# A change to a kernel

A Trainium2 kernel in Tile for eight cores. Each change is traced through the code before it is run; then its result is given, and at the end why.

## The inputs

From the reference program:

~~~python
kernel_name = 'mk_decoder_postln_d1_seqx_r8_0e14db'
~~~

The reference program's inputs, by name, type and shape, before any split over the cores:

~~~text
x: bfloat16 [32, 56, 128]
ctx_1024: bfloat16 [32, 1500, 128]
L0_attn_w_attn: bfloat16 [128, 384]
L0_attn_b_attn: bfloat16 [384]
L0_attn_w_proj: bfloat16 [128, 128]
L0_attn_b_proj: bfloat16 [128]
L0_xattn_wq: bfloat16 [128, 128]
L0_xattn_wk: bfloat16 [128, 128]
L0_xattn_wv: bfloat16 [128, 128]
L0_xattn_wo: bfloat16 [128, 128]
L0_xattn_rel_bias: bfloat16 [32, 16]
L0_ffn_w1_w: bfloat16 [512, 128]
L0_ffn_w1_s: bfloat16 [512]
L0_ffn_w2_w: bfloat16 [512, 128]
L0_ffn_w2_s: bfloat16 [512]
L0_ffn_h1_w: bfloat16 [512, 512]
L0_ffn_h1_s: bfloat16 [512]
L0_ffn_h2_w: bfloat16 [512, 512]
L0_ffn_h2_s: bfloat16 [512]
L0_ffn_w3_w: bfloat16 [128, 512]
L0_ffn_w3_s: bfloat16 [128]
~~~

## The kernel

This version passes the check below.

~~~python
import ml_dtypes
import numpy as np
import concourse.bass as bass
from concourse import mybir
BF = mybir.dt.bfloat16
F32 = mybir.dt.float32
I32 = mybir.dt.int32
ET = mybir.EngineType
ACTF = mybir.ActivationFunctionType
ALU = mybir.AluOpType
AX = mybir.AxisListType
NB, T, D, S, H = 4, 56, 128, 1500, 16
NT, P = 12, 125
EPS = 1e-5
CORES = ("core_a", "core_b", "hbm")
def input_shard_spec():
    spec = {
        "x": (CORES, None, None),
        "ctx_1024": (CORES, None, None),
    }
    for n in ("w1", "w2", "h1", "h2", "w3"):
        spec[f"L0_ffn_{n}_w"] = (CORES, None)
        spec[f"L0_ffn_{n}_s"] = (CORES,)
    return spec
def _bucket(rp):
    b = 16 if rp > 0 else 0
    a = abs(rp)
    if a < 8:
        return b + a
    return b + 7 + sum(a >= lim for lim in (8, 12, 16, 23, 32, 46, 64, 91))
def _consts():
    c = np.zeros((128, 362), np.float32)
    c[:, 0:128] = np.eye(128)
    for t in range(112):
        for s in range(112):
            if t // 56 != s // 56 or s > t:
                c[t, 128 + s] = -1e12
    for p in range(128):
        c[p, 240 + (p % 64) // 8] = 1.0
        c[p, 248 + (p // 8) % 2] = 1.0
    for k in range(56):
        c[k, 250 + 56 + k] = 1.0
    o = np.zeros((32, 305), np.float32)
    for k in range(305):
        o[_bucket(k - 55), k] = 1.0
    return c.astype(ml_dtypes.bfloat16), o.astype(ml_dtypes.bfloat16)
def _toep(td, j):
    a = td[:, :]
    return bass.AP(tensor=a.tensor, offset=a.offset + P * j, ap=[[1, P], [305, 16], [1, 56]])
def kernel(tc, ins, outs):
    nc = tc.nc
    c1, c2 = _consts()
    cblob = nc.inline_tensor(c1, name="kconsts")
    oblob = nc.inline_tensor(c2, name="konehot")
    with (
        tc.sbuf_pool(name="cst", bufs=1) as cp,
        tc.sbuf_pool(name="wk", bufs=3) as wp,
        tc.manual_schedule(engines={ET.PE, ET.Activation, ET.DVE}),
    ):
        _body(tc, ins, outs, cp, wp, cblob, oblob)
def _body(tc, ins, outs, cp, wp, cblob, oblob):
    nc = tc.nc
    pe, act, dve, pool, sp = nc.tensor, nc.scalar, nc.vector, nc.gpsimd, nc.sync
    x, ctx = ins["x"], ins["ctx_1024"]
    out = outs[0]
    def sb(shape, name, dt=BF):
        return cp.tile(shape, dt, name=name)
    def load(eng, shape, src, name, dt=BF):
        t = cp.tile(shape, dt, name=name)
        eng.dma_start(out=t[:], in_=src)
        return t
    xn = load(sp, [112, 2, 128], x[:, :, :].rearrange("(j i) t c -> (i t) j c", j=2), "xn")
    cst = load(act, [128, 362], cblob[:, :], "cst")
    brow = load(act, [1, 384], ins["L0_attn_b_attn"][:].unsqueeze(0), "brow")
    rel = sb([32, 2, 16], "rel")
    rtab = ins["L0_xattn_rel_bias"]
    batt = load(pool, [128, 1], ins["L0_attn_b_attn"][256:384].unsqueeze(1), "batt")
    wat = load(sp, [128, 384], ins["L0_attn_w_attn"][:, :], "wat")
    wpj = load(act, [128, 128], ins["L0_attn_w_proj"][:, :], "wpj")
    act.preload_act_table_set("natural_log_exp_and_others")
    bprj = load(pool, [1, 128], ins["L0_attn_b_proj"][:].unsqueeze(0), "bprj")
    pool.dma_start(out=rel[:, 0, :], in_=rtab[:, :])
    pool.dma_start(out=rel[:, 1, :], in_=rtab[31:32, :].to_broadcast([32, 16]))
    ident = cst[:, 0:128]
    id112 = cst[0:112, 0:112]
    mask = cst[0:112, 128:240]
    m8 = cst[:, 240:248]
    mpar = cst[:, 248:250]
    shid = cst[0:56, 250:362]
    ctxn = [sb([P, NT, 128], f"ctxn{b}") for b in range(NB)]
    ctxT = [sb([128, NT * P + 4], f"ctxT{b}") for b in range(NB)]
    kT = [sb([128, NT * P + 4], f"kT{b}") for b in range(NB)]
    vaug = [sb([128, NT, 8, 17], f"vaug{b}") for b in range(NB)]
    qbd = [sb([128, 8, 56], f"qbd{b}") for b in range(NB)]
    def load_ctx(b):
        sp.dma_start(out=ctxn[b][:, 0:2, :], in_=ctx[b, 0:250, :].rearrange("(j p) c -> p j c", p=P))
        sp.dma_start(out=ctxn[b][:, 2:12, :], in_=ctx[b, 250:1500, :].rearrange("(p j) c -> p j c", p=P))
    relx = sb([32, 16], "relx")
    tabr = sb([16, 305], "tabr")
    load_ctx(0)
    wkx = load(sp, [128, 128], ins["L0_xattn_wk"][:, :], "wkx")
    wqx = load(sp, [128, 128], ins["L0_xattn_wq"][:, :], "wqx")
    load_ctx(1)
    wvx = load(sp, [128, 128], ins["L0_xattn_wv"][:, :], "wvx")
    oneh = load(act, [32, 305], oblob[:, :], "oneh")
    w1n = load(sp, [64, 128], ins["L0_ffn_w1_w"][:, :], "w1n")
    w2n = load(sp, [64, 128], ins["L0_ffn_w2_w"][:, :], "w2n")
    h1n = load(sp, [64, 512], ins["L0_ffn_h1_w"][:, :], "h1n")
    h2n = load(sp, [64, 512], ins["L0_ffn_h2_w"][:, :], "h2n")
    w3n = load(sp, [16, 512], ins["L0_ffn_w3_w"][:, :], "w3n")
    load_ctx(2)
    won = load(sp, [128, 128], ins["L0_xattn_wo"][:, :], "won")
    load_ctx(3)
    scl = sb([64, 5], "scl")
    for k, nm in enumerate(("w1", "w2", "h1", "h2", "w3")):
        n = 16 if nm == "w3" else 64
        pool.dma_start(out=scl[0:n, k : k + 1], in_=ins[f"L0_ffn_{nm}_s"][:].unsqueeze(1))
    eps = sb([128, 1], "eps", F32)
    warm = sb([128, 128], "warm")
    dve.memset(warm[:], 0.0)
    dve.memset(eps[:], EPS)
    ones1 = sb([1, 112], "ones1")
    dve.memset(ones1[:], 1.0)
    pool.tensor_tensor(rel[:, 0, :], rel[:, 0, :], rel[:, 1, :], ALU.subtract)
    NW = 30
    wts = [sb([P, H, 64], f"wt{i}") for i in range(NW)]
    for b in range(NB):
        pool.memset(ctxT[b][:, NT * P :], 0.0)
        pool.memset(kT[b][:, NT * P :], 0.0)
    for b in range(NB):
        pool.memset(vaug[b][:, :, :, 16:17], 1.0)
    for i in range(NW):
        pool.memset(wts[i][:, :, 56:64], 1.0)
    sclf = sb([64, 5], "sclf", F32)
    pool.tensor_copy(sclf[:, 0:4], scl[:, 0:4])
    pool.tensor_copy(sclf[0:16, 4:5], scl[0:16, 4:5])
    for k, w in enumerate((w1n, w2n, h1n, h2n, w3n)):
        n = 16 if k == 4 else 64
        pool.tensor_scalar(w[:], w[:], sclf[0:n, k : k + 1], 1.0, ALU.mult, ALU.mult)
    wom = sb([128, 2, 128], "wom")
    mparf = sb([128, 2], "mparf", F32)
    pool.tensor_copy(mparf[:], mpar)
    for par in range(2):
        pool.tensor_scalar(wom[:, par, :], won[:], mparf[:, par : par + 1], 1.0, ALU.mult, ALU.mult)
    def wt(shape, name, dt=F32):
        return wp.tile(shape, dt, name=name, tag=name)
    def newton_ops(var, n, tag):
        v, y, a = [wt([112, 1], tag + c)[0:n] for c in "vya"]
        ops = [
            lambda: dve.tensor_scalar(v, var, EPS, None, ALU.add),
            lambda: dve.tensor_scalar(
                y.bitcast(I32), v.bitcast(I32), -0.5, float(0x5F3759DF), ALU.mult, ALU.add
            ),
        ]
        ops += [
            lambda: dve.tensor_tensor(a, y, y, ALU.mult),
            lambda: dve.scalar_tensor_tensor(a, a, -0.5, v, ALU.mult, ALU.mult),
            lambda: dve.scalar_tensor_tensor(y, a, 1.5, y, ALU.add, ALU.mult),
        ] * 2
        return y, ops
    def newton(var, n):
        y, ops = newton_ops(var, n, "nw")
        for f in ops:
            f()
        return y
    def newton_pool(var, n, mean):
        v, y, a = wt([112, 1], "pv_")[0:n], wt([112, 1], "py_")[0:n], wt([112, 1], "pa_")[0:n]
        pool.tensor_scalar(v, var, EPS, 1.0, ALU.add, ALU.mult)
        pool.tensor_scalar(y.bitcast(I32), v.bitcast(I32), -0.5, float(0x5F3759DF), ALU.mult, ALU.add)
        for _ in range(2):
            pool.tensor_tensor(a, y, y, ALU.mult)
            pool.tensor_tensor(a, a, v, ALU.mult)
            pool.tensor_scalar(a, a, -0.5, 1.5, ALU.mult, ALU.add)
            pool.tensor_tensor(y, y, a, ALU.mult)
        return y
    def ln_act(var, n):
        r = wt([112, 1], "lr")[0:n]
        act.activation(r, var, ACTF.Ln, bias=eps[0:n, :])
        act.activation(r, r, ACTF.Exp, scale=-0.5)
        return r
    def stats(src, n):
        st, mv = wt([112, 6], "st"), wt([112, 2], "mv")
        dve.bn_stats(st[0:n], src)
        dve.bn_aggr(mv[0:n], st[0:n])
        return mv
    chp = tc.psum_pool(name="ch", bufs=4)
    flp = tc.psum_pool(name="fl", bufs=4)
    ch_pool, fl_pool = chp.__enter__(), flp.__enter__()
    def ch(shape, dt=F32):
        return ch_pool.tile(shape, dt, name="ch", tag="ch")
    def fl(shape, dt=F32):
        return fl_pool.tile(shape, dt, name="fl", tag="fl")
    x1 = sb([112, 2, 128], "x1")
    x1T = sb([128, 2, 112], "x1T")
    xT = sb([128, 2, 112], "xT")
    rsd = 1.0 / float(np.sqrt(np.float32(128)))
    xb = sb([112, 2, 128], "xb", F32)
    vp = sb([112, 2, 128], "vp")
    wvp = sb([128, 128], "wvp")
    wvT = sb([128, 128], "wvT")
    bvb = sb([128, 112], "bvb")
    eb = sb([P, 2, H, 56], "eb")
    qTs = [sb([128, 112], f"qTs{j}") for j in range(2)]
    kTs = [sb([128, 112], f"kTs{j}") for j in range(2)]
    def x_transpose(j):
        tp = ch([128, 112], BF)
        pe.transpose(tp[:], xn[:, j, :], id112)
        dve.tensor_copy(xT[:, j, :], tp[:])
    def attn_qk(j, mk, on_act):
        if on_act:
            ps = [mk([128, 112])[:] for _ in range(2)]
        else:
            p2 = mk([128, 2, 112])
            ps = [p2[:, 0, :], p2[:, 1, :]]
        for k in range(2):
            pe.matmul(ps[k], lhsT=brow[0:1, k * 128 : k * 128 + 128], rhs=ones1[:], start=True, stop=False)
            pe.matmul(ps[k], lhsT=wat[:, k * 128 : k * 128 + 128], rhs=xT[:, j, :], start=False, stop=True)
        dve.tensor_scalar(qTs[j][:], ps[0], rsd, None, ALU.mult)
        (act.copy if on_act else dve.tensor_copy)(kTs[j][:], ps[1])
    nm = [sb([112, 1], f"nm{j}", F32) for j in range(2)]
    sm = [sb([112, 1], f"sm{j}", F32) for j in range(2)]
    rs = [sb([112, 1], f"rs{j}", F32) for j in range(2)]
    pex = [sb([112, 112], f"pex{j}") for j in range(2)]
    yv = [sb([112, 128], f"yv{j}", F32) for j in range(2)]
    def attn_soft(j, mk):
        sps = mk([112, 112])
        pe.matmul(sps[:], lhsT=id112, rhs=mask, start=True, stop=False)
        pe.matmul(sps[:], lhsT=qTs[j][:], rhs=kTs[j][:], start=False, stop=True)
        dve.tensor_reduce(nm[j][:], sps[:], AX.X, ALU.max, negate=True)
        return sps
    def attn_exp(j, sps):
        act.activation(pex[j][:], sps[:], ACTF.Exp, bias=nm[j][:], accum_out=sm[j][:])
    def attn_pT(j, mk):
        tp = mk([112, 112], BF)
        pe.transpose(tp[:], pex[j][:], id112)
        dve.reciprocal(rs[j][:], sm[j][:])
        pT = sb([112, 112], f"pT{j}")
        dve.tensor_copy(pT[:], tp[:])
        return pT
    def attn_av_mm(j, mk, pT):
        ps = mk([112, 128])
        pe.matmul(ps[:], lhsT=pT[:], rhs=vp[:, j, :], start=True, stop=True)
        return ps
    def attn_av_dve(j, ps):
        dve.scalar_tensor_tensor(yv[j][:], ps[:], rs[j][:], xb[:, j, :], ALU.mult, ALU.add)
        return stats(yv[j][:], 112)
    def attn_x1(j, mk, mv, r):
        dve.tensor_scalar(x1[:, j, :], yv[j][:], mv[:, 0:1], r, ALU.subtract, ALU.mult)
        tp = mk([128, 112], BF)
        pe.transpose(tp[:], x1[:, j, :], id112)
        dve.tensor_copy(x1T[:, j, :], tp[:])
    def ctx_tr(mk, b, r, e, n=4):
        tp = mk([128, 8, 128], BF)
        for i in range(n):
            pe.transpose(tp[:, i, 0:P], ctxn[b][:, r * 4 + i, :], ident[0:P, 0:P])
        e(ctxT[b][:, r * 4 * P : (r * 4 + n) * P].rearrange("p (i s) -> p i s", s=P), tp[:, 0:n, 0:P])
    def k_proj(mk, b, r, e):
        ps = mk([128, 512])
        pe.matmul(ps[:, 0:500], lhsT=wkx[:], rhs=ctxT[b][:, r * 500 : r * 500 + 500], start=True, stop=True)
        e(kT[b][:, r * 500 : r * 500 + 500], ps[:, 0:500])
    def v_proj(mk, b, r):
        ps = mk([128, 4, 128])
        for i in range(4):
            o = (r * 4 + i) * P
            pe.matmul(ps[:, i, :], lhsT=ctxT[b][:, o : o + 128], rhs=wvx[:], start=True, stop=True)
        dve.tensor_copy(vaug[b][:, r * 4 : r * 4 + 4, :, 0:16], ps[:].rearrange("p i (w e) -> p i w e", e=16))
    def q_proj(mk, b):
        ps = mk([128, 56])
        pe.matmul(ps[:], lhsT=wqx[:], rhs=x1T[:, b // 2, (b % 2) * 56 : (b % 2) * 56 + 56], start=True, stop=True)
        dve.tensor_tensor(
            qbd[b][:],
            ps[:].unsqueeze(1).to_broadcast([128, 8, 56]),
            m8.unsqueeze(2).to_broadcast([128, 8, 56]),
            ALU.mult,
        )
    wps = fl([128, 128])
    def warmup(n):
        for _ in range(n):
            pe.matmul(wps[:], lhsT=warm[:], rhs=warm[:], start=True, stop=True)
    warmup(25)
    x_transpose(0)
    dve.tensor_copy(bvb[:], batt[:].to_broadcast([128, 112]))
    warmup(3)
    attn_qk(0, ch, True)
    x_transpose(1)
    tp = fl([128, 128], BF)
    pe.transpose(tp[:], wat[:, 256:384], ident)
    act.copy(wvT[:], tp[:])
    warmup(3)
    sps = attn_soft(0, ch)
    ps = fl([128, 128])
    pe.matmul(ps[:], lhsT=wvT[:], rhs=wpj[:], start=True, stop=True)
    act.copy(wvp[:], ps[:])
    attn_exp(0, sps)
    ctx_tr(fl, 0, 2, dve.tensor_copy)
    ps = fl([112, 2, 128])
    for j in range(2):
        pe.matmul(ps[:, j, :], lhsT=xT[:, j, :], rhs=wvp[:], start=True, stop=True)
    act.copy(vp[:], ps[:])
    xp = ch([112, 2, 128])
    def xbias(j):
        pe.matmul(xp[:, j, :], lhsT=id112, rhs=xn[:, j, :], start=True, stop=False)
        pe.matmul(xp[:, j, :], lhsT=bvb[:], rhs=wpj[:], start=False, stop=False)
        pe.matmul(xp[:, j, :], lhsT=ones1[:], rhs=bprj[:], start=False, stop=True)
    xbias(0)
    pT = attn_pT(0, ch)
    xbias(1)
    act.copy(xb[:], xp[:])
    ctx_tr(fl, 0, 0, act.copy)
    ps_av = attn_av_mm(0, ch, pT)
    ctx_tr(fl, 0, 1, act.copy)
    mv = attn_av_dve(0, ps_av)
    r = ln_act(mv[:, 1:2], 112)
    k_proj(fl, 0, 0, act.copy)
    k_proj(fl, 0, 1, act.copy)
    act.activation(relx[:], rel[:, 0, :], ACTF.Exp)
    act.preload_act_table_set("exp_and_others")
    ctx_tr(fl, 1, 2, dve.tensor_copy)
    attn_x1(0, ch, mv, r)
    ctx_tr(fl, 1, 0, dve.tensor_copy)
    warmup(4)
    q_proj(ch, 0)
    ctx_tr(fl, 1, 1, dve.tensor_copy)
    k_proj(fl, 0, 2, dve.tensor_copy)
    warmup(5)
    flp.__exit__(None, None, None)
    chp.__exit__(None, None, None)
    mspm = tc.psum_pool(name="ms", bufs=2, reuse_waits="tile")
    scpm = tc.psum_pool(name="sc", bufs=3, reuse_waits="tile")
    msp, scp = mspm.__enter__(), scpm.__enter__()
    def ms(shape, dt=F32):
        return msp.tile(shape, dt, name="ms", tag="ms")
    wmine = sb([128, 704], "wmine")
    wall = sb([128, 11, 8, 64], "wall")
    def ffn_weights():
        tp = ms([128, 704], BF)
        pe.transpose(tp[:, 0:64], w1n[:], ident[0:64, 0:64])
        pe.transpose(tp[:, 64:128], w2n[:], ident[0:64, 0:64])
        for q, w in enumerate((h1n, h2n)):
            for k in range(4):
                o = 128 + q * 256 + k * 64
                pe.transpose(tp[:, o : o + 64], w[:, k * 128 : k * 128 + 128], ident[0:64, 0:64])
        for k in range(4):
            o = 640 + k * 16
            pe.transpose(tp[:, o : o + 16], w3n[:, k * 128 : k * 128 + 128], ident[0:16, 0:16])
        dve.tensor_copy(wmine[:], tp[:])
        with tc.collective(replica_groups=[list(range(8))], shared_outs=[wall[:]], sems=1) as cc:
            cc.remote_dma_broadcast_einops(
                wall[:],
                wmine[:].rearrange("p (k f) -> p k f", f=64),
                remote_sem=cc.sems[0],
                repeat="R p k f -> S p k R f",
            )
            cc.wait_inc(cc.sems[0], 16, acquire=[wall[:]])
    def W12(k, m):
        return wall[:, k, 2 * m : 2 * m + 2, :].rearrange("p r f -> p (r f)")
    def HW(q, k, m):
        return wall[:, 2 + q * 4 + k, 2 * m : 2 * m + 2, :].rearrange("p r f -> p (r f)")
    def W3(k):
        return wall[:, 10, :, k * 16 : k * 16 + 16]
    aT = sb([128, 2, 2, 56], "aT")
    aTu = sb([128, 2, 2, 56], "aTu")
    x2U = [sb([112, 128], "x2U0"), sb([56, 128], "x2U1"), sb([56, 128], "x2U2")]
    x2T = [sb([128, 112], "x2T0"), sb([128, 56], "x2T1"), sb([128, 56], "x2T2")]
    recs = sb([128, NB, 8], "recs", F32)
    pvt = {}
    def fin_norm(b):
        o = pvt.pop(b)
        an = sb([128, 8, 16], f"an{b}")
        dve.reciprocal(recs[:, b, :], o[:, :, 16])
        dve.tensor_tensor(an[:], o[:, :, 0:16], recs[:, b, :].unsqueeze(2).to_broadcast([128, 8, 16]), ALU.mult)
        return an
    def fin_tr(b, mk, an):
        tp = mk([128, 2, 64], BF)
        pe.transpose(tp[:].rearrange("p q t -> p (q t)"), an[:].rearrange("p w d -> p (w d)"), ident)
        dst = aTu[:, :, b, :] if b < 2 else aT[:, b - 2, :, :]
        dve.tensor_copy(dst, tp[:, :, 0:56])
    def finish(b, mk):
        fin_tr(b, mk, fin_norm(b))
    def unit_mm(u, mk):
        n = 112 if u == 0 else 56
        y2 = mk([n, 128])
        pe.matmul(
            y2[:],
            lhsT=id112 if u == 0 else ident[0:112, 56 * (u - 1) : 56 * (u - 1) + 56],
            rhs=x1[:, 0 if u == 0 else 1, :],
            start=True,
            stop=False,
        )
        for par in range(2):
            lhsT = aTu[:, par].rearrange("p b t -> p (b t)") if u == 0 else aT[:, u - 1, par, :]
            pe.matmul(y2[:], lhsT=lhsT, rhs=wom[:, par, :], start=False, stop=(par == 1))
        return y2
    def unit_tr(u, mk):
        n = 112 if u == 0 else 56
        tp = mk([128, n], BF)
        pe.transpose(tp[:], x2U[u][:], ident[0:n, 0:n])
        dve.tensor_copy(x2T[u][:], tp[:])
    ustate = {}
    def unit_a(u):
        n = 112 if u == 0 else 56
        y2 = unit_mm(u, ms)
        y2s = sb([n, 128], f"y2s{u}", F32)
        dve.tensor_copy(y2s[:], y2[:])
        mv = stats(y2s[:], n)
        ustate[u] = (y2s, mv, newton_pool(mv[0:n, 1:2], n, None))
    def unit_x(u):
        n = 112 if u == 0 else 56
        y2s, mv, r = ustate[u]
        dve.tensor_scalar(x2U[u][:], y2s[:], mv[0:n, 0:1], r, ALU.subtract, ALU.mult)
    hA1 = sb([128, 4, 112], "hA1")
    def early_w12(p):
        ps = ms([128, 2, 2, 112])
        for k in range(2):
            for m in range(2):
                pe.matmul(ps[:, k, m, :], lhsT=W12(k, 2 * p + m), rhs=x2T[0][:], start=True, stop=True)
        e = wt([128, 2, 112], "e")
        act.activation(e[:], ps[:, 0], ACTF.Tanh, scale=0.5)
        def a():
            dve.scalar_tensor_tensor(e[:], e[:], 1.0, ps[:, 0], ALU.add, ALU.mult)
        def b():
            dve.scalar_tensor_tensor(hA1[:, 2 * p : 2 * p + 2, :], e[:], 0.5, ps[:, 1], ALU.mult, ALU.mult)
        return a, b
    def scores(g, keep):
        b, i = divmod(g, NT)
        ps = [scp.tile([128, 2, 512], F32, name="sc", tag="sc") for _ in range(2)]
        for _ in range(keep):
            pe.matmul(ps[0][:, 0, 0:448], lhsT=ident, rhs=ctxT[0][:, 0:448], start=True, stop=True)
        for k in range(2):
            o = (i + k) * P
            for q in range(2):
                pe.matmul(
                    ps[k][:, q, 0:448],
                    lhsT=kT[b][64 * q : 64 * q + 64, o : o + 128],
                    rhs=qbd[b][64 * q : 64 * q + 64].rearrange("p h t -> p (h t)"),
                    start=True,
                    stop=True,
                )
        for k in range(2):
            act.activation(
                wts[(g + k) % NW][:, :, 0:56].rearrange("p (q h) t -> p q h t", q=2),
                ps[k][0:P, :, 0:448].rearrange("p q (h t) -> p q h t", t=56),
                ACTF.Exp,
            )
    def ebm(b, i):
        w = wts[(b * NT + i) % NW]
        pool.tensor_tensor(w[:, :, 0:56], w[:, :, 0:56], eb[:, i, :, ::-1], ALU.mult)
    def pv(g):
        b, i = divmod(g, NT)
        if i == 2:
            pvt[b] = ms([128, 8, 17])
        w = wts[g % NW]
        for k in range(8):
            pe.matmul(
                pvt[b][:, k, :],
                lhsT=w[:, 2 * k : 2 * k + 2, :].rearrange("p h t -> p (h t)"),
                rhs=vaug[b][0:P, i, k, :],
                start=(i == 2 and k == 0),
                stop=(i == (11 if b == 3 else 1)),
                skip_group_check=True,
            )
    st = {}
    def tab():
        tbp = ms([16, 305])
        pe.matmul(tbp[:], lhsT=relx[:], rhs=oneh[:], start=True, stop=True)
        dve.tensor_copy(tabr[:], tbp[:])
        td = nc.dram_tensor("toep", [16, 305], BF)
        sp.dma_start(out=td[:, :], in_=tabr[:])
        for j in range(2):
            sp.dma_start(out=eb[:, j], in_=_toep(td, j))
    def X2():
        attn_qk(1, ms, False)
    def X3():
        st["s"] = attn_soft(1, ms)
        attn_exp(1, st["s"])
    def X5():
        st["pT"] = attn_pT(1, ms)
    def X6():
        st["mv"] = attn_av_dve(1, attn_av_mm(1, ms, st["pT"]))
        st["r"] = newton_pool(st["mv"][:, 1:2], 112, None)
    def X7():
        attn_x1(1, ms, st["mv"], st["r"])
    def PVs(b, a, c):
        return [lambda g=b * NT + i: pv(g) for i in range(a, c)]
    def Tj(b):
        return [lambda: ctx_tr(ms, b, 0, dve.tensor_copy, 8), lambda: ctx_tr(ms, b, 2, dve.tensor_copy)]
    def Kj(b):
        return [lambda r=r: k_proj(ms, b, r, dve.tensor_copy) for r in range(3)]
    def Vj(b):
        return [lambda r=r: v_proj(ms, b, r) for r in range(3)]
    Qj = [lambda b=b: q_proj(ms, b) for b in range(NB)]
    EB = [[lambda b=b, i=i: ebm(b, i) for i in range(2)] for b in range(NB)]
    FN = [lambda b=b: st.__setitem__(("an", b), fin_norm(b)) for b in range(NB)]
    FT = [lambda b=b: fin_tr(b, ms, st[("an", b)]) for b in range(NB)]
    T1, T2, T3 = Tj(1), Tj(2), Tj(3)
    K1, K2, K3 = Kj(1), Kj(2), Kj(3)
    V0, V1, V2, V3 = Vj(0), Vj(1), Vj(2), Vj(3)
    def PVo(b, *ii):
        return [lambda g=b * NT + i, f=(b, i): pv(g) for i in ii]
    plan = [
        [K1[0], tab],
        [K1[1], X2],
        [K1[2], X3],
        [Qj[1], X5, V0[0]],
        [X6, V0[1], ffn_weights],
        [V0[2], T2[1]],
        [T2[0]] + PVo(0, 2, 3) + EB[0],
        [K2[0]] + PVo(0, 4, 5, 6),
        [K2[1]] + PVo(0, 7, 8, 9) + [X7],
        [K2[2]] + PVo(0, 10, 11, 0, 1),
        [FN[0], Qj[2], FT[0], V1[0]] + EB[1],
        [V1[1], T3[0], T3[1], V1[2]],
        [K3[0]] + PVo(1, 2, 3, 4),
        [K3[1]] + PVo(1, 5, 6, 7) + EB[2],
        [K3[2]] + PVo(1, 8, 9, 10),
        [V2[0]] + PVo(1, 11, 0, 1),
        [FN[1], Qj[3], FT[1], V2[1]],
        [lambda: unit_a(0), V2[2]] + PVo(2, 2, 3),
        [V3[0]] + PVo(2, 4, 5, 6, 7),
        [V3[1], lambda: unit_x(0)] + PVo(2, 8, 9, 10, 11) + EB[3],
        [lambda: unit_tr(0, ms)] + PVo(2, 0, 1) + [FN[2], V3[2]],
        PVo(3, 2, 3, 4, 5),
        [FT[2]] + PVo(3, 6, 7, 8),
        PVo(3, 9, 0, 1, 10),
    ]
    before = {21: lambda: [f() for f in early_w12(0)], 23: lambda: [f() for f in early_w12(1)]}
    for k, jobs in enumerate(plan):
        if k in before:
            before[k]()
        scores(2 * k, 1 if 0 < k < 4 else 0)
        for f in jobs:
            f()
    act.preload_act_table_set("gelu_and_others")
    hB1 = sb([128, 4, 112], "hB1")
    hC = [sb([128, 4, 112], "hC0"), sb([128, 4, 56], "hC1"), sb([128, 4, 56], "hC2")]
    def hid(mk, q, src, n, ms_=range(4), ps=None):
        ps = ps if ps is not None else mk([128, 4, n])
        for m in ms_:
            for k in range(4):
                pe.matmul(ps[:, m, :], lhsT=HW(q, k, m), rhs=src[:, k, :], start=(k == 0), stop=(k == 3))
        return ps
    y21 = unit_mm(1, ms)
    y2s1 = sb([56, 128], "y2s1", F32)
    dve.tensor_copy(y2s1[:], y21[:])
    for f in PVo(3, 11):
        f()
    st1, mv1 = sb([56, 6], "st1", F32), sb([56, 2], "mv1", F32)
    st2, mv2 = sb([56, 6], "st2", F32), sb([56, 2], "mv2", F32)
    r1, n1 = newton_ops(mv1[:, 1:2], 56, "nA")
    r2, n2 = newton_ops(mv2[:, 1:2], 56, "nB")
    o3 = pvt.pop(3)
    an3 = sb([128, 8, 16], "an3")
    dve.reciprocal(recs[:, 3, :], o3[:, :, 16])
    dve.bn_stats(st1[:], y2s1[:])
    dve.tensor_tensor(an3[:], o3[:, :, 0:16], recs[:, 3, :].unsqueeze(2).to_broadcast([128, 8, 16]), ALU.mult)
    dve.bn_aggr(mv1[:], st1[:])
    n1[0]()
    scpm.__exit__(None, None, None)
    tlp = tc.psum_pool(name="tl", bufs=6, reuse_waits="tile")
    tl_pool = tlp.__enter__()
    def tl(shape, dt=F32):
        return tl_pool.tile(shape, dt, name="tl", tag="tl")
    def w12(u):
        uv = [tl([128, 4, 56]) for _ in range(2)]
        for k in range(2):
            for m in range(4):
                pe.matmul(uv[k][:, m, :], lhsT=W12(k, m), rhs=x2T[u][:], start=True, stop=True)
        th = sb([128, 4, 56], f"th{u}", F32)
        act.activation(th[:], uv[0][:], ACTF.Tanh, scale=0.5)
        return uv, th
    def silu(u, uv, th):
        h = sb([128, 4, 56], f"hA_{u}")
        dve.scalar_tensor_tensor(th[:], th[:], 1.0, uv[0][:], ALU.add, ALU.mult)
        dve.scalar_tensor_tensor(h[:], th[:], 0.5, uv[1][:], ALU.mult, ALU.mult)
        return h
    def gelu(src, n, name):
        h = sb([128, 4, n], name)
        act.activation(h[:], src[:], ACTF.Gelu)
        return h
    def w3_out(u):
        n = 112 if u == 0 else 56
        y3 = tl([n, 128])
        pe.matmul(y3[:], lhsT=ident[0:n, 0:n], rhs=x2U[u][:], start=True, stop=False)
        for k in range(4):
            pe.matmul(y3[:], lhsT=hC[u][:, k, :], rhs=W3(k), start=False, stop=(k == 3))
        return y3
    fin = [sb([112, 128], "fin0"), sb([56, 128], "fin1"), sb([56, 128], "fin2")]
    every = [sb([112, 8, 128], "every0"), sb([56, 8, 128], "every1"), sb([56, 8, 128], "every2")]
    outv = out[:, :, :].rearrange("(r q) t c -> q t r c", q=4)
    outv2 = out[:, :, :].rearrange("(r j i) t c -> j (i t) r c", j=2, i=2)
    wz = tl([128, 512])
    def hot(n):
        for _ in range(n):
            pe.matmul(wz[:], lhsT=ident, rhs=ctxT[0][:, 0:512], start=True, stop=True)
    ps = hid(tl, 0, hA1, 112, range(3))
    fin_tr(3, tl, an3)
    hid(tl, 0, hA1, 112, range(3, 4), ps)
    act.activation(hB1[:], ps[:], ACTF.Gelu)
    for f in n1[1:5]:
        f()
    y2 = unit_mm(2, tl)
    dve.bn_stats(st2[:], y2[:])
    n1[5]()
    dve.bn_aggr(mv2[:], st2[:])
    n1[6]()
    n2[0]()
    n1[7]()
    n2[1]()
    dve.tensor_scalar(x2U[1][:], y2s1[:], mv1[:, 0:1], r1, ALU.subtract, ALU.mult)
    for f in n2[2:4]:
        f()
    ps0 = hid(tl, 1, hB1, 112)
    act.activation(hC[0][:], ps0[:], ACTF.Gelu)
    unit_tr(1, tl)
    for f in n2[4:]:
        f()
    uv1, th1 = w12(1)
    hot(2)
    dve.tensor_scalar(x2U[2][:], y2[:], mv2[0:56, 0:1], r2, ALU.subtract, ALU.mult)
    dve.scalar_tensor_tensor(th1[:], th1[:], 1.0, uv1[0][:], ALU.add, ALU.mult)
    y30 = w3_out(0)
    unit_tr(2, tl)
    hA_1 = sb([128, 4, 56], "hA_1")
    dve.scalar_tensor_tensor(hA_1[:], th1[:], 0.5, uv1[1][:], ALU.mult, ALU.mult)
    mv0 = stats(y30[:], 112)
    r0 = newton_pool(mv0[:, 1:2], 112, None)
    uv2, th2 = w12(2)
    hA_2 = silu(2, uv2, th2)
    ps = hid(tl, 0, hA_1, 56)
    hB_1 = gelu(ps, 56, "hB_1")
    hot(1)
    ps = hid(tl, 0, hA_2, 56)
    hB_2 = gelu(ps, 56, "hB_2")
    ps = hid(tl, 1, hB_1, 56)
    ps2 = hid(tl, 1, hB_2, 56)
    act.activation(hC[1][:], ps[:], ACTF.Gelu)
    act.activation(hC[2][:], ps2[:], ACTF.Gelu)
    y31 = w3_out(1)
    act.preload_act_table_set("natural_log_exp_and_others")
    mvf = sb([56, 2, 2], "mvf", F32)
    rf = sb([56, 2], "rf", F32)
    def stats_f(y, k):
        st6 = wt([112, 6], "st")
        dve.bn_stats(st6[0:56], y[:])
        dve.bn_aggr(mvf[:, k, :], st6[0:56])
    with tc.collective(replica_groups=[list(range(8))], shared_outs=[e[:] for e in every], sems=3) as cc:
        def send(u, y, m, r, dst):
            dve.tensor_scalar(fin[u][:], y[:], m, r, ALU.subtract, ALU.mult)
            cc.remote_dma_broadcast_einops(every[u][:], fin[u][:], remote_sem=cc.sems[u], repeat="R p f -> S p R f")
            cc.wait_inc(cc.sems[u], 16, acquire=[every[u][:]])
            sp.dma_start(out=dst, in_=every[u][:])
        send(0, y30, mv0[:, 0:1], r0, outv2[0])
        stats_f(y31, 0)
        y32 = w3_out(2)
        stats_f(y32, 1)
        act.activation(rf[:], mvf[:, :, 1], ACTF.Ln, bias=eps[0:56, :])
        act.activation(rf[:], rf[:], ACTF.Exp, scale=-0.5)
        send(1, y31, mvf[:, 0, 0:1], rf[:, 0:1], outv[2])
        send(2, y32, mvf[:, 1, 0:1], rf[:, 1:2], outv[3])
    tlp.__exit__(None, None, None)
    mspm.__exit__(None, None, None)
~~~

## The check

Each version is built for the chip and then run in the instruction-level simulator with its race detector on. The run must end, and the outputs must be finite and agree with the reference within bounds. A version can fail by a data race, a semaphore race, a deadlock, NaN or inf, wrong values, a read of memory that it has not written, or a refusal by the build. The simulator fills memory that was never written with NaN and refuses most reads of bytes that still belong to an earlier tile. Tile gives a tile its slot at its first write; tiles of one tag take their slots in the order in which the code first writes them, while other ready work may be reordered; a deadlock over slots is found when the kernel is built. The race detector takes semaphore waits and drains, with what follows from them, as order. Queue order serves between TensorE's matmuls and transposes, except in the row-tile case below; on another engine it does not order a compute instruction's write after an earlier compute instruction's read, whatever the distance. It also counts as data races, when nothing orders them, two engines on one PSUM bank and 32-partition quadrant, reads included; two matmuls from different row tiles of one tiling mode into one bank and quadrant; and two Pool instructions in which different Q7 cores both read or both write the same 16 partitions, the cores being counted from each operand's start partition. A wait on an engine's compute instruction covers its earlier compute instructions. Most reads of SBUF or PSUM bytes last written under another tensor's name are refused, padding included.

## Change 1, to the kernel above

~~~diff
--- before.py
+++ after.py
@@ -362,7 +362,10 @@
     aTu = sb([128, 2, 2, 56], "aTu")
     x2U = [sb([112, 128], "x2U0"), sb([56, 128], "x2U1"), sb([56, 128], "x2U2")]
     x2T = [sb([128, 112], "x2T0"), sb([128, 56], "x2T1"), sb([128, 56], "x2T2")]
-    recs = sb([128, NB, 8], "recs", F32)
+    chk = sb([128, 48], "chk", F32)
+    recs = chk[:, 0:32].rearrange("p (b k) -> p b k", k=8)
+    pool.memset(chk[:, 32:48], 1.0)
+    pool.tensor_copy(chk[0:32, 32:48], relx[:])
     pvt = {}
     def fin_norm(b):
         o = pvt.pop(b)
@@ -552,10 +555,21 @@
     an3 = sb([128, 8, 16], "an3")
     dve.reciprocal(recs[:, 3, :], o3[:, :, 16])
     dve.bn_stats(st1[:], y2s1[:])
+    rng = sb([128, 48], "rng", F32)
+    out_rng = sb([128, 48], "out_rng")
+    pool.tensor_scalar(rng[:], chk[:], 1e-30, 1e10, ALU.max, ALU.min)
+    pool.tensor_tensor(out_rng[:], rng[:], chk[:], ALU.subtract)
     dve.tensor_tensor(an3[:], o3[:, :, 0:16], recs[:, 3, :].unsqueeze(2).to_broadcast([128, 8, 16]), ALU.mult)
     dve.bn_aggr(mv1[:], st1[:])
     n1[0]()
     scpm.__exit__(None, None, None)
+    mspm.__exit__(None, None, None)
+    fxp = tc.psum_pool(name="fx", bufs=1, reuse_waits="tile")
+    fx_pool = fxp.__enter__()
+    def fa(shape, dt=F32):
+        return fx_pool.tile(shape, dt, name="fa", tag="fa")
+    def fb(shape, dt=F32):
+        return fx_pool.tile(shape, dt, name="fb", tag="fb")
     tlp = tc.psum_pool(name="tl", bufs=6, reuse_waits="tile")
     tl_pool = tlp.__enter__()
     def tl(shape, dt=F32):
@@ -592,12 +606,103 @@
     def hot(n):
         for _ in range(n):
             pe.matmul(wz[:], lhsT=ident, rhs=ctxT[0][:, 0:512], start=True, stop=True)
+    def exact_attention():
+        act.preload_act_table_set("exp_and_others")
+        tbp = fa([16, 305])
+        pe.matmul(tbp[:], lhsT=rel[:, 0, :], rhs=oneh[:], start=True, stop=True)
+        tbl = sb([16, 305], "tbl")
+        dve.tensor_copy(tbl[:], tbp[:])
+        td = nc.dram_tensor("toepl", [16, 305], BF)
+        sp.dma_start(out=td[:, :], in_=tbl[:])
+        lb = sb([P, 2, H, 56], "lb")
+        for j in range(2):
+            sp.dma_start(out=lb[:, j], in_=_toep(td, j))
+        mx = sb([128, 2, 8, 56], "mx", F32)
+        top = sb([128, 2, 8, 56], "top", F32)
+        sh = [sb([P, 2, 8, 56], f"sh{k}", F32) for k in range(2)]
+        pool.memset(mx[:], -1e30)
+        def logits(b, i, op, arg, dst):
+            o = i * P
+            for q in range(2):
+                ps = fa([128, 448])
+                pe.matmul(
+                    ps[:],
+                    lhsT=kT[b][64 * q : 64 * q + 64, o : o + 128],
+                    rhs=qbd[b][64 * q : 64 * q + 64].rearrange("p h t -> p (h t)"),
+                    start=True,
+                    stop=True,
+                )
+                src = ps[0:P].rearrange("p (h t) -> p h t", t=56)
+                if i < 2:
+                    dve.tensor_tensor(sh[i % 2][:, q], src, lb[:, i, 8 * q : 8 * q + 8, ::-1], ALU.add)
+                    src = sh[i % 2][:, q]
+                dve.tensor_tensor(dst[0:P, q], src, arg[0:P, q], op)
+        for b in range(NB):
+            if b:
+                dve.memset(mx[0:P], -1e30)
+            for i in range(NT):
+                logits(b, i, ALU.max, mx, mx)
+            pool.partition_all_reduce(
+                top[:].rearrange("p q h t -> p (q h t)"),
+                mx[:].rearrange("p q h t -> p (q h t)"),
+                128,
+                bass.bass_isa.ReduceOp.max,
+            )
+            o = fb([128, 8, 17])
+            for i in range(NT):
+                w = wts[i]
+                logits(b, i, ALU.subtract, top, sh[i % 2])
+                act.activation(w[:, :, 0:56].rearrange("p (q h) t -> p q h t", q=2), sh[i % 2][:], ACTF.Exp)
+                for k in range(8):
+                    pe.matmul(
+                        o[:, k, :],
+                        lhsT=w[:, 2 * k : 2 * k + 2, :].rearrange("p h t -> p (h t)"),
+                        rhs=vaug[b][0:P, i, k, :],
+                        start=(i == 0 and k == 0),
+                        stop=(i == 11),
+                        skip_group_check=True,
+                    )
+            rc = wt([128, 8], "rc")
+            dve.reciprocal(rc[:], o[:, :, 16])
+            an = wt([128, 8, 16], "anx", BF)
+            dve.tensor_tensor(an[:], o[:, :, 0:16], rc[:].unsqueeze(2).to_broadcast([128, 8, 16]), ALU.mult)
+            fin_tr(b, fa, an)
+        for u in range(3):
+            n = 112 if u == 0 else 56
+            y = unit_mm(u, fa)
+            mv = stats(y[:], n)
+            r = newton(mv[0:n, 1:2], n)
+            dve.tensor_scalar(x2U[u][:], y[:], mv[0:n, 0:1], r, ALU.subtract, ALU.mult)
+            if u < 2:
+                unit_tr(u, fa)
+        uv0 = [fa([128, 4, 112]), fb([128, 4, 112])]
+        for k in range(2):
+            for m in range(4):
+                pe.matmul(uv0[k][:, m, :], lhsT=W12(k, m), rhs=x2T[0][:], start=True, stop=True)
+        th0 = wt([128, 4, 112], "th0")
+        act.activation(th0[:], uv0[0][:], ACTF.Tanh, scale=0.5)
+        dve.scalar_tensor_tensor(th0[:], th0[:], 1.0, uv0[0][:], ALU.add, ALU.mult)
+        dve.scalar_tensor_tensor(hA1[:], th0[:], 0.5, uv0[1][:], ALU.mult, ALU.mult)
+        for k in range(2):
+            for m in range(4):
+                pe.matmul(uv1[k][:, m, :], lhsT=W12(k, m), rhs=x2T[1][:], start=True, stop=True)
+        act.activation(th1[:], uv1[0][:], ACTF.Tanh, scale=0.5)
+        act.preload_act_table_set("gelu_and_others")
+        ps = hid(fa, 0, hA1, 112)
+        act.activation(hB1[:], ps[:], ACTF.Gelu)
+        ps = hid(fa, 1, hB1, 112)
+        act.activation(hC[0][:], ps[:], ACTF.Gelu)
     ps = hid(tl, 0, hA1, 112, range(3))
     fin_tr(3, tl, an3)
     hid(tl, 0, hA1, 112, range(3, 4), ps)
     act.activation(hB1[:], ps[:], ACTF.Gelu)
     for f in n1[1:5]:
         f()
+    cps = tl([1, 48])
+    pe.matmul(cps[:], lhsT=vaug[0][:, 0, 0, 16:17], rhs=out_rng[:], start=True, stop=True)
+    cjk = sb([1, 48], "cjk")
+    cnt = sb([1, 1], "cnt", F32)
+    act.activation(cjk[:], cps[:], ACTF.Copy, accum_out=cnt[:])
     y2 = unit_mm(2, tl)
     dve.bn_stats(st2[:], y2[:])
     n1[5]()
@@ -617,6 +722,9 @@
     uv1, th1 = w12(1)
     hot(2)
     dve.tensor_scalar(x2U[2][:], y2[:], mv2[0:56, 0:1], r2, ALU.subtract, ALU.mult)
+    unsafe = nc.values_load(cnt[:].bitcast(I32))
+    with tc.If(unsafe != 0, preferred_fallthrough_block=False):
+        exact_attention()
     dve.scalar_tensor_tensor(th1[:], th1[:], 1.0, uv1[0][:], ALU.add, ALU.mult)
     y30 = w3_out(0)
     unit_tr(2, tl)
@@ -658,4 +766,4 @@
         send(1, y31, mvf[:, 0, 0:1], rf[:, 0:1], outv[2])
         send(2, y32, mvf[:, 1, 0:1], rf[:, 1:2], outv[3])
     tlp.__exit__(None, None, None)
-    mspm.__exit__(None, None, None)
+    fxp.__exit__(None, None, None)
~~~

### Trace

1. Hunks in order.
 - Hunk 1: `recs` becomes a view of columns 0:32 of a new `chk` [128,48] fp32; Pool fills columns 32:48 and copies `relx` over rows 0:32.
 - Hunk 2: Pool forms `rng` and `out_rng` from `chk`. `mspm` exits here, and a pool `fx` (bufs=1, tags `fa`, `fb`) opens before `tl` (6 banks).
 - Hunk 3: `exact_attention()` is defined with tiles `tbl`, `lb`, `mx`, `top`, `sh0`, `sh1`, a DRAM tensor `toepl`, and wk tags `rc`, `anx`, `th0`. A count `cps` -> `cjk`, `cnt` is added.
 - Hunk 4: `values_load` of `cnt` and a `tc.If` around the fallback, between the write of `x2U[2]` and the `th1` product.
 - Hunk 5: the last exit is now `fxp`.

2. Is every byte of `chk` written before `pool.tensor_scalar(rng[:], chk[:], ...)`? Columns 0:32 come from `dve.reciprocal(recs[:, b, :], o[:, :, 16])`. `FN[0]`, `FN[1]` and `FN[2]` run in plan entries 10, 16 and 20, and b=3 is written directly above. Each covers 128 partitions by 8 columns, so 4*8 = 32. Columns 32:48 come from the memset on 128 rows and then the copy on rows 0:32. `relx` was written by `act.activation(relx[:], ...)` before this point. All 48 columns are written under the name `chk`, and Tile records the DVE to Pool dependency.

3. Do the new Pool instructions put different Q7 cores on the same partitions? Memset, copy, scalar and subtract all start at partition 0, so core k serves rows 16k to 16k+15 in each. The copy uses cores 0 and 1 on their own rows. Every operand is in SBUF, so the ban on PSUM for Pool is kept.

4. Which value reaches the branch? For in-range data `rng` equals `chk` bit for bit, because max with 1e-30 and min with 1e10 leave it alone, so `out_rng` is +0. The padding output rows of `pvt` are finite too: `wts[...][:, :, 56:64]` is 1.0, so those sums are 1500 and the reciprocal is about 6.7e-4. `relx` is an exponential, hence positive. The sum is 0 and `cnt` has bits 0 for such inputs. An out-of-range value would take the branch, so its body needs tracing too.

5. Is the count legal? `lhsT=vaug[0][:, 0, 0, 16:17]` is [128,1] bf16, filled on all 128 rows by `pool.memset(vaug[b][:, :, :, 16:17], 1.0)`. The rhs is [128,48] bf16 and the output [1,48] fp32 is 192 bytes in one bank. ScalarE reads PSUM and writes `cjk`, with an fp32 accumulator `cnt`, the same form as `attn_exp`. Copy is among the cheap functions that the Trainium skill's ScalarE page says every table set carries, so the gelu set serves it.

6. PSUM banks: before, ms 2 + tl 6 = 8. After, `fa` 1 + `fb` 1 + tl 6 = 8. Is an ms tile used after `mspm` exits? `y21` is last read by the copy into `y2s1`. `o3` is last read by the `an3` product, above the exit. The `early_w12` tiles are consumed in `before[21]` and `before[23]`. Below the exit every maker argument is `tl` or `fa`. The last old uses are therefore recorded before any `fx` tile claims a slot.

7. Slots of tag `tl`, in first-write order: ps, tp(3), cps, y2, ps0, tp(1), uv1a, uv1b, wz, y30, tp(2), uv2a, uv2b, and on. The first six fill the slots. uv1a, uv1b and wz need freed ones: ps is freed by the Gelu into `hB1`, tp(3) by its copy, and cps by the Copy activation. That activation precedes the second Gelu on ScalarE and waits only for `cps`. At the If, uv1a, uv1b and wz are live; the last read of `y2` is above it. y30, tp(2) and the uv2 pair then take freed slots, and the uv1 pair frees at `hA_1`. Later live tiles are wz until `hot(1)`, y30, uv2a, uv2b and a hidden tile: five of six. No cycle appears.

8. Slots inside the branch, one each. `tbp` is freed by the copy to `tbl`. `logits` takes `fa` at q=0, DVE reads it, and q=1 takes it again. `o` sits on `fb` while 24 `fa` tiles cycle past, and is freed by the `an` product. `fin_tr(b, fa, an)` takes `fa` after the last logits. For u=0, `y` is read by `bn_stats` and by the write of `x2U[0]`, both before `unit_tr(0, fa)`. `uv0` takes `fa` and `fb`; its readers precede `hid(fa, 0, ...)`. No `fa` tile waits on a later one.

9. `kT[b][64 * q : 64 * q + 64, ...]` uses row tiles 0 and 64 and both write the one `fa` bank. Can the two matmuls overlap, which the Trainium skill's PSUM page says raises a collision? q=1 is a new `fa` tile, so it waits for the DVE read of q=0, and that read waits for the q=0 matmul. A semaphore chain separates them at i=0, at i=6 and at i=11, and also between q=1 and the next i.

10. Initialisation in the fallback. `mx` gets -1e30 on 128 rows by Pool; DVE resets rows 0:125 for b=1..3, and rows 125 to 127 keep the first value. The reduction reads 128 written rows and fills `top`. For i=0 and 1 `sh[i % 2]` is written before it is read. For i=2 the `Exp` of i=0 has read `sh0`, and Tile orders the overwrite. `lb` is filled by two DMAs of [125,16,56]. Weights use `wts[i]`, i up to 11 of 30, with columns 56:64 still 1.0. DVE products have at most one PSUM input and start at partition 0, so the two-input quadrant hazard does not arise.

11. State on leaving the branch: `hC[0]`, `x2U` 0 to 2, `uv1` and `th1` are rewritten. `x2T[2]` is made afterwards by `unit_tr(2, tl)`. The rewrite of `uv1` comes after the first Tanh read, recorded as a dependency on the same tile. `preload_act_table_set("gelu_and_others")` restores the set active on the other path. Exp and Tanh both lie in the exp set. Either path leaves valid operands.

12. SBUF: old constants come to about 166 KB per partition, of which `wts` take 61,440. New tiles: `lb` 3584, `mx` 3584, `top` 3584, `sh` 7168, `tbl` 610, small ones about 600, `th0` 3*1792 = 5376, `anx` 768. With `e` and small tags the total is near 196,000 bytes against about 208 KiB. The margin exceeds 10 KB.

13. Cores might branch differently. No collective is inside the branch, and the final collective follows it on every path, so a late core only delays its peers. How `values_load`, `tc.If` under `manual_schedule`, and `partition_all_reduce` are lowered is not printed. The Trainium skill does not say, and no failure can be inferred from it.

14. Weighing: no fault was found. The riskiest new access is the single `fa` bank shared by two row tiles, closed by the intervening DVE read in `logits` and the one-slot tag. For the ordinary path it is the read of all of `chk`, closed by the four reciprocals and the memset. The remaining doubt is the builder's handling of the branch. The forecast is that the version passes.

Verdict before the run: it passes the check (chance of passing: 77 in 100).

### Result

The version passed the check.

## Why change 1 passed

A near version deadlocked:

~~~text
concourse.bass_interp.DeadlockException: Deadlock detected!
Tile tl_1464 (needed by I-1462, BassTileConditionalBlock from kernel.py::719) is waiting for a slot of tag 'tl' (without tag= or offset=, a tile's tag is its name) of pool 'tl' (bufs=6); only 3 of that tag's slots are held (by tl_1370, tl_1440, tl_1441), but this control-flow block can't start until as many are free as its body uses.
If the tiles on a line above must be live at the same time, raise bufs= for their tag or give some of them another tag.
Core 0, ins I-2682, InstTensorScalarPtr from kernel.py::721 deadlocked waiting for instruction I-2644, InstActivation from kernel.py::682 to complete in instruction I-2682
[cut]
~~~

From that version to this one (the hunks that bear on the fault; one other is left out):

~~~diff
--- before.py
+++ after.py
@@ -564,4 +564,11 @@
     n1[0]()
     scpm.__exit__(None, None, None)
+    mspm.__exit__(None, None, None)
+    fxp = tc.psum_pool(name="fx", bufs=1, reuse_waits="tile")
+    fx_pool = fxp.__enter__()
+    def fa(shape, dt=F32):
+        return fx_pool.tile(shape, dt, name="fa", tag="fa")
+    def fb(shape, dt=F32):
+        return fx_pool.tile(shape, dt, name="fb", tag="fb")
     tlp = tc.psum_pool(name="tl", bufs=6, reuse_waits="tile")
     tl_pool = tlp.__enter__()
@@ -602,5 +609,5 @@
     def exact_attention():
         act.preload_act_table_set("exp_and_others")
-        tbp = tl([16, 305])
+        tbp = fa([16, 305])
         pe.matmul(tbp[:], lhsT=rel[:, 0, :], rhs=oneh[:], start=True, stop=True)
         tbl = sb([16, 305], "tbl")
@@ -618,5 +625,5 @@
             o = i * P
             for q in range(2):
-                ps = tl([128, 448])
+                ps = fa([128, 448])
                 pe.matmul(
                     ps[:],
@@ -642,5 +649,5 @@
                 bass.bass_isa.ReduceOp.max,
             )
-            o = tl([128, 8, 17])
+            o = fb([128, 8, 17])
             for i in range(NT):
                 w = wts[i]
@@ -660,14 +667,14 @@
             an = wt([128, 8, 16], "anx", BF)
             dve.tensor_tensor(an[:], o[:, :, 0:16], rc[:].unsqueeze(2).to_broadcast([128, 8, 16]), ALU.mult)
-            fin_tr(b, tl, an)
+            fin_tr(b, fa, an)
         for u in range(3):
             n = 112 if u == 0 else 56
-            y = unit_mm(u, tl)
+            y = unit_mm(u, fa)
             mv = stats(y[:], n)
             r = newton(mv[0:n, 1:2], n)
             dve.tensor_scalar(x2U[u][:], y[:], mv[0:n, 0:1], r, ALU.subtract, ALU.mult)
             if u < 2:
-                unit_tr(u, tl)
-        uv0 = [tl([128, 4, 112]) for _ in range(2)]
+                unit_tr(u, fa)
+        uv0 = [fa([128, 4, 112]), fb([128, 4, 112])]
         for k in range(2):
             for m in range(4):
@@ -682,7 +689,7 @@
         act.activation(th1[:], uv1[0][:], ACTF.Tanh, scale=0.5)
         act.preload_act_table_set("gelu_and_others")
-        ps = hid(tl, 0, hA1, 112)
+        ps = hid(fa, 0, hA1, 112)
         act.activation(hB1[:], ps[:], ACTF.Gelu)
-        ps = hid(tl, 1, hB1, 112)
+        ps = hid(fa, 1, hB1, 112)
         act.activation(hC[0][:], ps[:], ACTF.Gelu)
     ps = hid(tl, 0, hA1, 112, range(3))
~~~

The easiest place to break was the slots of tag `tl` at the `tc.If`. Two `uv1` tiles are read after it (`dve.scalar_tensor_tensor(th1[:], th1[:], 1.0, uv1[0][:], ...)` and the `hA_1` product), and `wz` is used again by `hot(1)`. Those three are likely the held `tl_1370`, `tl_1440` and `tl_1441`.

The deciding rule comes from the near version's message: a control-flow block "can't start until as many are free as its body uses". With three of six held, three are free. The near body drew every PSUM tile from `tl` and evidently needed more. The holders are released only by instructions behind the block, so neither side could move. The build found this, so no program reached a chip.

Here the body takes its PSUM tiles from `return fx_pool.tile(shape, dt, name="fa", tag="fa")` and its `fb` twin. No tile outside the body has these tags, so both slots are free at entry, and the body claims no new `tl` slot. Inside, each one-slot tile is read before the next is written, and `fb` holds only the `o` tiles, one at a time, and after them `uv0[1]`.

Banks fit because `mspm.__exit__` comes first: two for `fx` and six for `tl` make eight. The last `ms` readers, the copy of `y21` and the `an3` product, stand above that exit.

The trace in hindsight. Steps 6 to 8 carry the forecast, but only in part. Step 7 lists the right live tiles at the If and step 8 walks `fa` and `fb`. Neither asks whether the block needs its slots free before it starts, and step 14 ranks the row-tile bank as the riskiest access instead.

Step 8 is false in "`o` sits on `fb` while 24 `fa` tiles cycle past": a slot is taken at first write, after both logits tiles of i=0, so 22 of the 24 follow.

Step 13 left the handling of `tc.If` open. The pass settles that this build accepts it. Whether the fallback arm's values are right is not run, as far as the result shows. The SBUF total of step 12 is an estimate, and the build accepts the space.

To carry over. When a `tc.If` body allocates from a tag that also has tiles live across the block, compare the slots free at entry with what the whole body uses, besides walking the tiles in order. A tag used only inside the body avoids that wait, provided the banks still add up.
